# A change to a kernel

A Trainium2 kernel in raw Bass. Each change is traced through the code before it is run; then its result is given, and at the end why.

## The inputs

From the reference program:

~~~python
kernel_name = 'mk_flamingo_gated_d2_seqx_r4_040c79'
~~~

The reference program's inputs, by name, type and shape:

~~~text
x: float32 [2, 1024, 256]
ctx_768: float32 [2, 154, 192]
g_xattn: float32 [2]
g_ffn: float32 [2]
L0_xattn_Wq: float32 [256, 1024]
L0_xattn_Wk: float32 [192, 1024]
L0_xattn_Wv: float32 [192, 1024]
L0_xattn_Wo: float32 [1024, 256]
L0_xattn_bo: float32 [256]
L0_ffn_W1: float32 [8, 256, 1024]
L0_ffn_b1: float32 [8, 1024]
L0_ffn_W2: float32 [8, 512, 256]
L0_ffn_b2: float32 [8, 256]
L0_ffn_Wr: float32 [256, 8]
L0_ffn_br: float32 [8]
L1_xattn_Wq: float32 [256, 1024]
L1_xattn_Wk: float32 [192, 1024]
L1_xattn_Wv: float32 [192, 1024]
L1_xattn_Wout: float32 [1024, 256]
L1_xattn_bout: float32 [256]
L1_ffn_cn_w1: float32 [256, 256]
L1_ffn_cn_b1: float32 [256]
L1_ffn_cn_w2: float32 [256, 128]
L1_ffn_cn_b2: float32 [128]
L1_ffn_cn_w3: float32 [128, 64]
L1_ffn_cn_b3: float32 [64]
L1_ffn_cn_w4: float32 [64, 1]
L1_ffn_cn_b4: float32 [1]
L1_ffn_gc_w1: float32 [256, 128]
L1_ffn_gc_b1: float32 [128]
L1_ffn_gc_w2: float32 [128, 64]
L1_ffn_gc_b2: float32 [64]
L1_ffn_gc_w3: float32 [64, 1]
L1_ffn_gc_b3: float32 [1]
L1_ffn_adaptive_range: float32 [1]
~~~

## The kernel

This version passes the check below. Parts that the changes do not touch are left out, as marked.

~~~python
from contextlib import ExitStack
import numpy as np
import concourse.bass as bass
from concourse import mybir
F32 = mybir.dt.float32
F32R = mybir.dt.float32r
U32 = mybir.dt.uint32
ALU = mybir.AluOpType
ACT = mybir.ActivationFunctionType
AX = mybir.AxisListType
P = 128
EPS = 1e-5
class Attention:
    def __init__(self, index, heads_per_step, keys, remainder_width, scale, bodies):
        self.index = index
# ... lines 16 to 25 left out
        self.tiles = 16 * index
        self.steps = 64 * index
        self.pairs = 8 * index
        self.groups = 32 * index
def flamingo(nc, t_in, out):
    B, S, D = t_in["x"].shape
    T = B * S
    NT = T // P
    DK = D // P
    _, NKEY, DC = t_in["ctx_768"].shape
    CK = DC // 2
    KEYS = B * NKEY
    INNER = t_in["L0_xattn_Wq"].shape[1]
    NC = INNER // P
    E, _, H2 = t_in["L0_ffn_W1"].shape
    H = H2 // 2
    HK = H // P
    L0 = Attention(0, 4, NKEY, 32, 64 ** -0.5,
# ... lines 44 to 47 left out
    STEPS = 4 * NT
    GROUPS = STEPS // 2
    PAIR = 2 * P
# ... lines 51 to 56 left out
    with ExitStack() as ctx:
# ... lines 58 to 60 left out
        def sem(name):
            if name not in sems:
                sems[name] = ctx.enter_context(nc.semaphore(name))
            return sems[name]
        banks = ctx.enter_context(nc.psum_tensor("banks", [P, 8, 512], F32))
# ... lines 66 to 85 left out
        before = sb("before", [P, P])
        def split_parts(offset, **shapes):
            with ExitStack() as place:
                if offset:
                    place.enter_context(nc.sbuf_tensor("before_" + "_".join(shapes), [P, offset], F32))
                return [place.enter_context(nc.sbuf_tensor(n, shape, F32R)) for n, shape in shapes.items()]
        xT0_high, = split_parts(0, xT0_high=[P, DK, PAIR])
        xT = sb("xT", [P, DK, PAIR])
        W1_SIZE = E * DK * H2
        L1_SIZE = DK * INNER + NC * 3 * P + NC * KEYS + NC * D
        HIGH_AT = W1_SIZE - (L1_SIZE - DK * INNER)
        cw_low, = split_parts(HIGH_AT - DK * 2 * D, cw_low=[P, DK, 2 * D])
        V_high, K_high, Wo_high = split_parts(HIGH_AT, V_high=[P, NC, 3, P], K_high=[P, NC, KEYS], Wo_high=[P, NC, D])
        BLK = 4 * P
        NB = T // BLK
        CYCLES = 3
        W2_SIZE = E * HK * D
        W2_low, W2_high = split_parts(0, W2_low=[P, E, HK, D], W2_high=[P, E, HK, D])
# ... lines 104 to 112 stand in the diff
            def __init__(self, name, size):
                self.buffer, self.at = sb(name, [P, size]), 0
            def part(self, n, pattern="p n -> p n", rows=P, dt=F32, **dims):
                view = self.buffer[0:rows, self.at:self.at + n]
                self.at += n
                if dt != F32:
                    view = view.bitcast(dt)
                return view.rearrange(pattern, **dims) if dims else view
        A_SIZE = 2 * NC * 308 + 2 * NC * 3 * P + 6 * 640 + 4 * NC * P
        L1_AT = RING * DK * H2 + E * D
        X_AT = A_SIZE - 152 - 2 * DK * PAIR
        Wq_low, V_low, K_low, Wo_low = split_parts(L1_AT, Wq_low=[P, DK, INNER], V_low=[P, NC, 3, P], K_low=[P, NC, KEYS],
                                                   Wo_low=[P, NC, D])
        q_high, q_low, pT_low = split_parts(0, q_high=[P, NC, PAIR], q_low=[P, NC, PAIR], pT_low=[P, 2, 5, PAIR])
        curT_high, = split_parts(0, curT_high=[P, NB, DK, BLK])
# ... lines 128 to 138 stand in the diff
        probs = reg_a.part(2 * 640, "p (r n) -> p r n", r=2)
        q0 = reg_a.part(NC * PAIR, "p (c n) -> p c n", c=NC)
        assert reg_a.at == P0_AT
        reg_a.at = P0_AT - NC * PAIR
        xn_middle = reg_a.part((MIDDLE - EARLY) * D, "p (t d) -> p t d", d=D)
# ... lines 144 to 149 stand in the diff
        normed = reg_a.part(640)
        xn_odd0 = reg_a.part(D)
        assert reg_a.at <= A_SIZE
        reg_a.at = 2 * NC * PAIR + 10 * PAIR
# ... lines 154 to 157 left out
        reg_a.at = 0
# ... lines 159 to 164 left out
        Wq1 = reg_a.part(DK * INNER, "p (k n) -> p k n", k=DK)
# ... lines 166 to 169 left out
        reg_a.at = A_SIZE - 152
        b1 = reg_a.part(E * 2 * HK, "p (e m) -> p e m", e=E)
        reg_a.at = 0
        Wk1 = reg_a.part(2 * INNER, "p (k n) -> p k n", rows=CK, k=2)
        reg_a.at = 2 * NC * KEYS
        TURNED = KEYS - 2 * P + KEYS
        Wv1 = reg_a.part(2 * INNER, "p (k n) -> p k n", rows=CK, k=2)
        ctx_shifted = reg_a.part(2 * TURNED, "p (k n) -> p k n", rows=CK, k=2)
        assert reg_a.at <= 2 * NC * KEYS + NC * 3 * P
        reg_a.at = NB * DK * BLK
# ... lines 180 to 185 left out
        Wo0_high, Wo0_low = split_parts(0, Wo0_high=[P, NC, D], Wo0_low=[P, NC, D])
        oT_high, oT_low = split_parts(0, oT_high=[P, NC, PAIR], oT_low=[P, NC, PAIR])
        pT_high, = split_parts(4 * INNER, pT_high=[P, 2, 5, PAIR])
        curT_low, = split_parts(NC * 2 * 2 * P, curT_low=[P, NB, DK, BLK])
        actT_high, actT_low = split_parts(2 * H, actT_high=[P, RING, HK, P], actT_low=[P, RING, HK, P])
        Wq_high, = split_parts(NC * 2 * 2 * P + 10 * PAIR, Wq_high=[P, DK, INNER])
        Wq0_low, o0T_low = split_parts(4 * INNER, Wq0_low=[P, DK, INNER], o0T_low=[P, NC, PAIR])
        reg_b = Region("region_b", 8704)
        Wk = reg_b.part(2 * INNER, "p (k n) -> p k n", rows=CK, k=2)
        Wv = reg_b.part(2 * INNER, "p (k n) -> p k n", rows=CK, k=2)
        Wq = reg_b.part(DK * INNER, "p (k n) -> p k n", k=DK)
        Wo = reg_b.part(NC * D, "p (c n) -> p c n", c=NC)
        reg_b.at = 0
        xn_late = reg_b.part((NT - MIDDLE) * D, "p (t d) -> p t d", d=D)
        reg_b.at = 4 * INNER
        xn_early = reg_b.part(EARLY * D, "p (t d) -> p t d", d=D)
        JU = reg_b.buffer[:, 0:NT * D].rearrange("p (t d) -> p t d", d=D)
        reg_b.at = 0
# ... lines 204 to 209 left out
        assert reg_b.at <= NC * 2 * 2 * P + 10 * PAIR
        XT0_LOW_AT = W2_SIZE + NC * V0_WIDTH + DK * INNER
        xeT = [part.rearrange("p (r k n) -> p r k n", r=2, k=DK)
               for part in (xT.ap().rearrange("p k n -> p (k n)"), w1_region[:, XT0_LOW_AT:XT0_LOW_AT + DK * PAIR])]
        F16 = mybir.dt.float16
        reg_b.at = 2 * INNER
        in_row = reg_b.part(TOP * NT * P // 2, "p (q m) -> p q m", dt=F16, q=TOP * NT)
        assert reg_b.at <= 4 * INNER
        reg_b.at = 6 * INNER
        numbered = reg_b.part(TOP * NT * SLOTS // 2, "p (q j) -> p q j", dt=F16, q=TOP * NT)
        in_tile = reg_b.part(TOP * NT * SLOTS, "p (q j) -> p q j", q=TOP * NT)
        reg_b.at = 6 * INNER + NC * D
# ... lines 222 to 228 left out
        at = [0]
# ... lines 230 to 303 left out
        probsT_ps = banks[:, 4:6, :].rearrange("p u n -> p (u n)")
        o_ps = banks[:, 6, :]
        misc_ps = banks[:, 7, :]
        block = ctx.enter_context(nc.Block())
# ... lines 308 to 314 stand in the diff
            for name, count in names_counts:
                eng.wait_ge(sem(name), count)
        def load_keys_or_values(eng, layer, n):
            w, dst, name = (("Wk", (Wk, Wk1)[layer], "wk_in0"), ("Wv", (Wv, Wv1)[layer], "wv_in0"))[n]
# ... lines 319 to 329 left out
        def kv_units():
            units = [("k", c, 0) for c in range(NC)]
            units += [(kind, b, half) for b in range(2) for kind in "vr" for half in range(2)]
            return units
# ... lines 334 to 339 stand in the diff
                kind, a, half = kv_units()[n]
# ... lines 341 to 350 stand in the diff
                        o, l, r = bank[:, 0:KEYS], Wk[:, k, a * P:(a + 1) * P], ctxT[:, k, :]
                    else:
                        r = Wv[:, k, half * 512:(half + 1) * 512]
                        start = a * NKEY
                        l = ctxT[:, k, start:start + P] if kind == "v" else ctx_rem[:, k, a, :]
                        o = bank
                    mm = pe.matmul(o, l, r, start=(k == 0), stop=(k == 1))
                mm.then_inc(sem("kv_ps"), 1)
        def keys_of(bank, i):
            return bank[64 * i:64 * i + 64, 0:KEYS].rearrange("p (b n) -> p b n", b=2)
        def head_keys(c, i):
            return K0[64 * i:64 * i + 64, :, c, 0:NKEY]
        def whole_values(part, half):
            return part[:, half * 4:half * 4 + 4, 0:256].rearrange("p c (i n) -> p c i n", n=P)[:, :, :, 0:64]
        def rest_values(part, half, j):
            rows = slice(32 * j, 32 * (j + 1))
            return part[rows, half * 4 + j // 2:half * 4 + 4:2, 192 + j % 2 * 64:192 + j % 2 * 64 + 64]
        def rest_bank(bank, j):
            return bank[32 * j:32 * (j + 1), :].rearrange("p (g h n) -> p g h n", g=2, h=4)[:, :, j, :]
        def dve_kv(dve, L, units):
            for n in units:
                kind, a, half = kv_units()[n]
                bank = kv_bank(n)
# ... lines 374 to 403 stand in the diff
        KV1_BANKS = (7, 6) + 2 * (0, 1, 2, 3) + (7, 0) + (4, 5)
        KV1_FREE = (0, 0) + (0, 0, 0, 0, 3, 4, 5, 6) + (2, 7) + (0, 0)
        KV1_AFTER_RANK, KV1_AFTER_TOKENS = 2, 12
        def pe_kv1(pe, units):
            for n in units:
                kind, a, half = KV1_UNITS[n]
# ... lines 410 to 415 left out
                keys = slice(0, KEYS) if a % 2 else slice(TURNED - KEYS, TURNED)
                bank = banks[:, KV1_BANKS[n]]
                for k in range(2):
                    if kind == "k":
                        mm = pe.matmul(bank[:, 0:KEYS], Wk1[:, k, a * P:(a + 1) * P], ctx_shifted[:, k, keys],
                                       start=(k == 0), stop=(k == 1))
                    else:
                        left = ctxT[:, k, a * P:(a + 1) * P] if kind == "v" else ctx_rem1[:, k, :]
                        mm = pe.matmul(bank, left, Wv1[:, k, half * 512:(half + 1) * 512], start=(k == 0), stop=(k == 1))
                mm.then_inc(sem("kv1_ps"), 1)
        def act_kv1(act, units):
            for n in units:
                kind, a, half = KV1_UNITS[n]
                act.wait_ge(sem("kv1_ps"), n + 1)
                bank = banks[:, KV1_BANKS[n]]
                if kind == "k":
                    last = act.activation(K1[:, a, :], bank[:, 0:KEYS], ACT.Copy, scale=L1.scale)
                elif kind == "v":
                    last = act.copy(V1[:, half * 4:half * 4 + 4, a, :], bank.rearrange("p (c n) -> p c n", c=4))
                else:
                    act.wait_ge(sem("v_zero"), 1)
                    for j in range(2):
                        rows = slice(64 * j, 64 * j + 64)
                        last = act.copy(V1[rows, half * 4 + j:half * 4 + 4:2, 2, :],
                                        bank[rows, :].rearrange("p (g j n) -> p g j n", g=2, j=2)[:, :, j, :])
# ... lines 441 to 448 left out
        def pe_split(pe, o, left, right, start, stop):
            pe.matmul(o, left[0], right[0], start=start, stop=False)
            pe.matmul(o, left[0], right[1], start=False, stop=False)
            return pe.matmul(o, left[1], right[0], start=False, stop=stop)
        def pe_pair_x(pe, L):
            for k in range(DK):
                for r, src in enumerate((xn, xn_odds[L.index])):
                    mm = pe.transpose(misc_ps[:, k * PAIR + r * P:k * PAIR + (r + 1) * P], src[:, k * P:(k + 1) * P],
                                      ident[:])
            mm.then_inc(sem("xt2_ps"), 1)
        def pe_pair_q(pe, L, g):
            (W_high, W_low), (x_high, x_low) = Wq_parts[L.index], xT_parts[L.index]
            for u in range(2):
                cols = slice((2 * g + u) * P, (2 * g + u + 1) * P)
                for k in range(DK):
                    mm = pe_split(pe, misc_ps[:, u * PAIR:(u + 1) * PAIR], (W_high[:, k, cols], W_low[:, k, cols]),
                                  (x_high[:, k, :], x_low[:, k, :]), k == 0, k == DK - 1)
            mm.then_inc(sem("q2_ps"), 1)
        def pe_pair_scores(pe, L, n, b):
            g, rows = n // 2, slice(n % 2 * P, (n % 2 + 1) * P)
            for u in range(2):
                c, o = 2 * g + u, scores[:, n % 2, u, 0:KEYS]
                if L is L0:
                    for i in range(2):
                        half = slice(64 * i, 64 * i + 64)
                        mm = pe.matmul(scores[:, n % 2, i, u * NKEY:(u + 1) * NKEY], q0[half, c, rows], K0[half, b, c, 0:NKEY],
                                       start=True, stop=True)
                else:
                    mm = pe_split(pe, o, (q_high[:, c, rows], q_low[:, c, rows]), (K_high[:, c, :], K_low[:, c, :]),
                                  True, True)
            mm.then_inc(sem("s_ps"), 1)
        def pe_pair_probsT(pe, L, n):
            row = normed if L is L0 else probs_row[:, n % 2]
            for m in range(5):
                mm = pe.transpose(probsT_ps[:, m * P:(m + 1) * P], row[:, m * P:(m + 1) * P], ident[:])
# ... lines 484 to 500 stand in the diff
            (o_high, o_low), (W_high, W_low) = oT_parts[L.index], Wo_parts[L.index]
            rows = slice(r * P, (r + 1) * P)
            for c in chunks:
                if c == NC - 2:
                    pe.wait_ge(sem("o2_sb"), L.groups + groups_done)
                mm = pe_split(pe, bank[:, 0:D], (o_high[:, c, rows], o_low[:, c, rows]), (W_high[:, c, :], W_low[:, c, :]),
                              c == 0, c == NC - 1)
            if c == NC - 1:
                mm.then_inc(sem("y_ps"), 1)
        def pe_warm(pe, count):
            for n in range(count):
# ... lines 512 to 517 stand in the diff
                pe_warm(pe, 20)
                pe.wait_ge(sem("gathered0"), 16)
                pe_warm(pe, 16)
            pe.wait_ge(sem("xn_ready"), t0 + 2)
            pe_pair_x(pe, L)
            if L is L0:
# ... lines 524 to 529 left out
            if L is L0:
                pe.wait_ge(sem("kv_sb"), NC)
                pe.wait_ge(sem("kv_high"), NC)
# ... lines 533 to 537 left out
            if L is L0:
                pe_pair_scores(pe, L, 1, 0)
                pe_kv(pe, range(NC, KV0))
            else:
                pe.wait_ge(sem("l1_low"), 4)
            def emit(i, first, last, before=None, batch=None, after=None):
                group = g0 + 4 * i
# ... lines 545 to 556 stand in the diff
                    if not (last and n == 7) and not (first and n == 0 and L is L0):
                        if n % 2 == 1:
                            pe.wait_ge(sem("q2_sb"), g0 + 4 * i + (n + 1) // 2 + 1)
                        if not (first and n == 0):
                            pe.wait_ge(sem("p_exp"), s0 + s)
                        pe_pair_scores(pe, L, (n + 1) % 8, after if n == 7 else batch)
# ... lines 563 to 569 stand in the diff
                    if n % 2 == 0 and not (first and n in (0, 2)):
                        pe_pair_pv(pe, L, (n // 2 - 2) % 4, 1, before if n < 3 else batch)
                next_scores(0)
                transposes(0)
# ... lines 574 to 583 left out
                if not first:
                    pe.wait_ge(sem("q2_sb"), g0 + 4 * i + 4)
                    if is_body(i, 1):
                        if L is L0:
# ... lines 588 to 617 left out
                if last and L is L0:
# ... lines 619 to 625 left out
                if last and L is L0:
# ... lines 627 to 630 left out
                if not last:
                    pe.wait_ge(sem("q2_sb"), g0 + 4 * i + 5)
                    pe_pair_q(pe, L, 1)
                values(7)
# ... lines 635 to 641 stand in the diff
                pe_rows(pe, 2)
            pe_pair_pv(pe, L, 2, 1, b)
            if L is L1:
                pe_turn(pe, 0)
# ... lines 646 to 652 stand in the diff
            if L is L1:
                pe_turn(pe, 1)
            else:
                pe_logits(pe, 3)
# ... lines 657 to 660 left out
            pe_pair_out(pe, L, 1, o_ps, range(NC), GROUPS)
        def stats_of(dve, t, which, slot=None):
            into = stats[:, t, :] if slot is None else loop_stats[:, slot, :]
            dve.bn_stats(into, tile_of(x, t)).then_inc(sem(f"stats_{which}"), 1)
        def aggregate(dve, t, which, count, signal=True, slot=None):
            if count is not None:
                dve.wait_ge(sem(f"stats_{which}"), count)
            into = mean_var[:, t] if slot is None else moments[:, slot]
            a = dve.bn_aggr(into, stats[:, t, :] if slot is None else loop_stats[:, slot, :])
            if signal:
                a.then_inc(sem(f"var_{which}"), 1)
        def pool_rstd(pool, t, n, which, count, slot=None):
            at = slice(t, t + n) if isinstance(t, int) else bass.ds(t, n)
            source = mean_var[:, at] if slot is None else moments[:, slot:slot + 1]
            pool.wait_ge(sem(f"var_{which}"), count)
            pool.tensor_tensor(mean_var[:, at], source, zero_eps[:, :].unsqueeze(1).broadcast_to([P, n, 2]), ALU.add)\
# ... lines 677 to 687 left out
        def dve_normalize(dve, t, into):
            dve.tensor_scalar(into[:], tile_of(x, t), column_of(mean_var[:, :, 0], t), column_of(rstd, t),
                              ALU.subtract, ALU.mult).then_inc(sem("xn_ready"), 1)
# ... lines 691 to 699 left out
        def W2_rest(dve, piece, count):
            dve.wait_ge(sem("W2_high"), count)
            dve.tensor_tensor(tile_of(W2_low_part, piece), tile_of(W2, piece), tile_of(W2_high_part, piece).bitcast(F32),
                              ALU.subtract).then_inc(sem("W2_split"), 1)
        def add_y(dve, L, t, r, y):
            t0 = NT * L.index
            dve.wait_ge(sem("y_ps"), t0 + t + 1)
            dve.wait_ge(sem("xb_ready"), t0 + t + 1)
            dve.scalar_tensor_tensor(tile_of(x, t), y, gates[:, L.index:L.index + 1],
                                     x_biased[:, r, :], ALU.mult, ALU.add).then_inc(sem("y_done"), 1)
        def last_stats(dve, L):
            t0 = NT * L.index
# ... lines 712 to 716 left out
        def dve_pairs(dve, L):
            t0, s0, x0, g0 = L.tiles, L.steps, L.pairs, L.groups
            o0 = OUT * L.index
# ... lines 720 to 728 left out
            def pair_q_rest(count, g):
                part = slice(2 * g, 2 * g + 2)
                dve.wait_ge(sem("q2_high"), count)
                dve.tensor_tensor(q_low[:, part, :], misc_ps.rearrange("p (u n) -> p u n", u=2),
                                  q_high[:, part, :].bitcast(F32), ALU.subtract).then_inc(sem("q2_sb"), 1)
            def pair_x_rest(count):
                high, low = xT_parts[L.index]
                dve.wait_ge(sem("xt2_high"), x0 + count)
                dve.tensor_tensor(low[:], misc_ps.rearrange("p (k n) -> p k n", k=DK),
                                  high[:].bitcast(F32), ALU.subtract).then_inc(sem("xt2_sb"), 1)
            def row_max(n, s):
                dve.wait_ge(sem("s_ps"), s0 + s + 1)
                into, source = negmax[:, n % 2, 0:L.hs], scores[:, n % 2, :, 0:KEYS]
                if L is L0:
                    into, source = into.rearrange("p (u i) -> p i u", u=2), source.rearrange("p i (u n) -> p i u n", u=2)
                dve.tensor_reduce(into, source, AX.X, ALU.max, negate=True).then_inc(sem("bias_ready"), 1)
            def reciprocals(n, s):
# ... lines 746 to 756 stand in the diff
                dve.wait_ge(sem("o2_high"), g0 + group + 1)
                dve.tensor_tensor(low[:, part, :], o_ps.rearrange("p (u n) -> p u n", u=2),
                                  high[:, part, :].bitcast(F32), ALU.subtract).then_inc(sem("o2_sb"), 1)
            def part_low(n):
                raw, high, low, c = L1_PARTS[n]
                dve.wait_ge(sem("l1_high"), n + 1)
                dve.tensor_tensor(low[:, c:c + 4], raw[:, c:c + 4], high[:, c:c + 4].bitcast(F32), ALU.subtract)                    .then_inc(sem("l1_low"), 1)
            def first_layer():
# ... lines 765 to 773 left out
                dve.wait_ge(sem("Wq0_high"), 2)
                dve.tensor_tensor(Wq0_low[:, 1], Wq[:, 1], Wq0_high[:, 1].bitcast(F32), ALU.subtract)\
# ... lines 776 to 782 left out
                for n in range(NC, KV0):
# ... lines 784 to 802 left out
            if L is L0:
# ... lines 804 to 806 left out
            def emit(i, first, last, before=None, batch=None, after=None):
                for n in range(8):
# ... lines 809 to 820 left out
                    if L is L0 and is_body(i, 1) and n == 1:
                        dve.wait_ge(sem("rstd_in"), 2)
                    if not (first and n == 0 and L is L0):
# ... lines 824 to 834 left out
                    if n in (1, 3) and not last:
                        into, m = (xn, 2 * i + 2) if n == 1 else (xn_odds[L.index], 2 * i + 3)
# ... lines 837 to 839 left out
                        dve_normalize(dve, m, into)
# ... lines 841 to 852 left out
                    if first and L is L0 and n in (1, 2, 3):
# ... lines 854 to 863 left out
                    if L is L0 and batch == 1 and not isinstance(i, int) and n in (2, 4, 6):
                        W2_rest(dve, 3 * i + n // 2 - 6, 3 * i + n // 2 - 15)
                    if L is L0 and last and n > 1:
# ... lines 867 to 873 left out
            probsT_rest(7, STEPS - 1)
            o_rest(2, GROUPS - 2)
            aggregate(dve, NT - 3, "out", None, slot=1)
            if L is L0:
# ... lines 878 to 883 left out
                add_y(dve, L, NT - 1, 1, o_ps[:, 0:D])
# ... lines 885 to 896 left out
            add_y(dve, L1, NT - 1, 1, o_ps[:, 0:D])
            last_stats(dve, L1)
            halves(dve)
        L1_PARTS = [(K1, K_high, K_low, 0), (K1, K_high, K_low, 4), (V1, V_high, V_low, 0), (V1, V_high, V_low, 4),
                    (Wo1, Wo_high, Wo_low, 0), (Wo1, Wo_high, Wo_low, 4)]
        def W2_high_piece(act, piece):
            act.copy(tile_of(W2_high_part, piece), tile_of(W2, piece)).then_inc(sem("W2_high"), 1)
        def act_pairs(act, L):
            s0, x0, g0 = L.steps, L.pairs, L.groups
            def x_high(count):
                act.wait_ge(sem("xt2_ps"), x0 + count)
                act.copy(xT_parts[L.index][0][:], misc_ps.rearrange("p (k n) -> p k n", k=DK)).then_inc(sem("xt2_high"), 1)
            def pair_q_high(count, g):
                act.wait_ge(sem("q2_ps"), g0 + count)
                if L is L0:
                    act.copy(q0[:, 2 * g:2 * g + 2, :], misc_ps.rearrange("p (u n) -> p u n", u=2)).then_inc(sem("q2_sb"), 1)
                else:
                    act.copy(q_high[:, 2 * g:2 * g + 2, :], misc_ps.rearrange("p (u n) -> p u n", u=2))\
                        .then_inc(sem("q2_high"), 1)
# ... lines 916 to 922 stand in the diff
                act.copy(oT_parts[L.index][0][:, 2 * g:2 * g + 2, :], o_ps.rearrange("p (u n) -> p u n", u=2))\
                    .then_inc(sem("o2_high"), 1)
            def exponentials(n, s):
                act.wait_ge(sem("bias_ready"), s0 + s + 1)
                if L is L0 and not (isinstance(s, int) and s < 2):
                    act.wait_ge(sem("p_norm"), s - 1)
                for u in range(L.hs):
                    if L is L0:
                        into = probs[:, n % 2, 160 * u:160 * u + NKEY]
                        source = scores[:, n % 2, u % 2, u // 2 * NKEY:(u // 2 + 1) * NKEY]
                    else:
                        into, source = probs1[:, n % 2, u, 12 * u:12 * u + KEYS], scores[:, n % 2, u, 0:KEYS]
                    e = act.activation(into, source, ACT.Exp, bias=negmax[:, n % 2, u:u + 1],
                                       accum_out=sums[:, n % 2, u:u + 1])
                e.then_inc(sem("p_exp"), 1)
# ... lines 938 to 947 stand in the diff
                for k in range(DK):
                    act.copy(Wq0_high[:, k], Wq[:, k]).then_inc(sem("Wq0_high"), 1)
                    act_kv(act, L, (2 + k,))
# ... lines 951 to 959 left out
                act.wait_ge(sem("v_pads"), 1)
                act.wait_ge(sem("wo_in0"), 16)
                for n in range(NC, KV0):
                    act_kv(act, L, (n,))
                    if n in (NC + 1, NC + 5):
                        part = slice((n - NC) // 4 * NC // 2, ((n - NC) // 4 + 1) * NC // 2)
                        act.copy(Wo0_high[:, part], Wo[:, part]).then_inc(sem("Wo_high"), 1)
            def second_layer():
                act.wait_ge(sem("ey_ps"), SLOTS)
                for raw, high, low, c in L1_PARTS:
                    act.copy(high[:, c:c + 4], raw[:, c:c + 4]).then_inc(sem("l1_high"), 1)
# ... lines 971 to 975 left out
            if L is L0:
# ... lines 977 to 979 left out
            def emit(i, first, last, before=None, batch=None, after=None):
                for n in range(8):
# ... lines 982 to 984 left out
                    if not (last and n == 7) and not (first and n == 0 and L is L0):
# ... lines 986 to 994 left out
                    if L is L0 and batch == 1 and not isinstance(i, int) and n in (1, 3, 5):
                        act.wait_ge(sem("w2_in"), 16)
                        W2_high_piece(act, 3 * i + n // 2 - 5)
                    if L is L0 and last and n > 5:
                        act_rows(act, n - 6)
            pair_bodies(act, L, emit)
            if L is L0:
                probsT_high(7, STEPS - 1)
# ... lines 1003 to 1010 left out
            probsT_high(7, STEPS - 1)
# ... lines 1012 to 1021 left out
        def gate_bias(pool, layer):
            pool.wait_ge(sem("bo_in"), 16 * (layer + 1))
            pool.tensor_tensor(gated_bo[:], gated_bo[:], gates[:, layer:layer + 1].broadcast_to([P, D]), ALU.mult)\
                .then_inc(sem("gbo_ready"), 1)
        def pool_first(pool):
            def emit(i, first, last, before, batch, after):
                for n in range(8):
# ... lines 1029 to 1033 left out
                    rc = recip[:, n % 2, 0:4].unsqueeze(2)
                    pool.tensor_tensor(normed[:, 0:512].rearrange("p (j n) -> p j n", j=4), pr[:, :, 0:P],
                                       rc.broadcast_to([P, 4, P]), ALU.mult)
                    pool.tensor_tensor(normed[:, 512:640].rearrange("p (j n) -> p j n", j=4), pr[:, :, P:160],
                                       rc.broadcast_to([P, 4, 32]), ALU.mult).then_inc(sem("p_norm"), 1)
                    if first:
                        pool.wait_ge(sem("Wo_high"), 2)
                        pool.wait_ge(sem("kv_ps"), KV0)
                        pool.tensor_tensor(Wo0_low[:, n], Wo[:, n], Wo0_high[:, n].bitcast(F32), ALU.subtract)\
# ... lines 1043 to 1052 left out
            pool.wait_ge(sem("Wq0_high"), 1)
            pool.tensor_tensor(Wq0_low[:, 0], Wq[:, 0], Wq0_high[:, 0].bitcast(F32), ALU.subtract)\
# ... lines 1055 to 1058 left out
            pair_bodies(pool, L0, emit)
            pool_rstd(pool, NT - 3, 1, "out", NT - 2, slot=1)
            pool_rstd(pool, NT - 2, 2, "out", OUT)
        def pool_pairs(pool):
            t0, s0 = NT, STEPS
            def emit(i, first, last):
                for n in range(8):
                    s, t, r, g = 8 * i + n, 2 * i + n // 4, n // 4, n % 4
                    pool.wait_ge(sem("recip_ready"), s0 + s + 1)
                    rc = recip[:, n % 2, 0:2].unsqueeze(2).broadcast_to([P, 2, 320])
# ... lines 1069 to 1091 left out
        def normalized_row(dve, t):
            dve.tensor_scalar(row_of_tile(t), x[:, t, :], mean_var[:, t, 0:1], rstd[:, t:t + 1],
                              ALU.subtract, ALU.mult).then_inc(sem("xe_ready"), 1)
# ... lines 1095 to 1110 left out
        def act_rows(act, n):
# ... lines 1112 to 1114 left out
            act.copy(xeT[n % 2], banks[:, XE_BANKS[n], :].rearrange("p (r k n) -> p r k n", r=2, k=DK))\
                .then_inc(sem("xet_sb"), 1)
        def choose(dve, t0, t1):
            at, n = slice(t0, t1), t1 - t0
            for t in range(t0, t1, 4):
                dve.wait_ge(sem("logit_ps"), t + 4)
                last = dve.tensor_tensor(logits[:, t:t + 4],
                                         logit_bank(t)[:, t * E:(t + 4) * E].rearrange("p (t e) -> p t e", t=4),
                                         br[:, :].unsqueeze(1).broadcast_to([P, 4, E]), ALU.add)
# ... lines 1124 to 1131 left out
            for c in range(TOP):
                last = dve.tensor_tensor(chosen[:, c, at], iota_e[:].unsqueeze(1).broadcast_to([P, n, E]),
                                         top_atf[:, at, c].unsqueeze(2).broadcast_to([P, n, E]), ALU.is_equal)
# ... lines 1135 to 1168 left out
        def pool_routing(pool):
# ... lines 1170 to 1172 left out
            rest = KEYS - 2 * P
# ... lines 1174 to 1182 left out
        def dve_routing(dve):
# ... lines 1184 to 1189 left out
            dve.tensor_tensor(weight[:, 0, :], top[:, :, 1], top[:, :, 0], ALU.subtract).then_inc(sem("margin_ready"), 1)
# ... lines 1191 to 1243 left out
        def act_routing(act):
# ... lines 1245 to 1247 left out
            act.copy(b1, banks[:, 5, 0:E * 2 * HK].rearrange("p (e m) -> p e m", e=E)).then_inc(sem("b1_ready"), 1)
# ... lines 1249 to 1307 left out
        def pe_experts(pe):
# ... lines 1309 to 1315 left out
            def hidden(r, i):
                pe.wait_ge(sem(f"w1_in{r}"), 16 * (i + 1))
                for part in range(2):
                    for m in range(HK):
                        cols = slice(part * H + m * P, part * H + (m + 1) * P)
# ... lines 1321 to 1347 left out
        def act_experts(act):
            act.wait_ge(sem("owner_ready"), 1)
            def evacuate_x(j, r):
                act.wait_ge(sem("xgt_ps"), j + 1)
                act.copy(xgT[:, r], misc_ps[:, 0:D].rearrange("p (k n) -> p k n", k=DK)).then_inc(sem("xgt_sb"), 1)
# ... lines 1353 to 1359 left out
            def act_high(j, r, reused):
# ... lines 1361 to 1363 left out
                act.copy(actT_high[:, r], act_sum).then_inc(sem("act_high"), 1)
            def query_high(n):
                act.copy(Wq_high_parts[:, n], Wq1_parts[:, n]).then_inc(sem("query_high"), 1)
# ... lines 1367 to 1417 left out
        def pool_experts(pool):
# ... lines 1419 to 1437 left out
            def emit(i):
                for j, r in body_tiles(i):
# ... lines 1440 to 1448 left out
                    if query_part(j) is not None:
                        n = query_part(j)
                        pool.wait_ge(sem("query_high"), n + 1)
                        pool.tensor_tensor(Wq_low_parts[:, n], Wq1_parts[:, n], Wq_high_parts[:, n].bitcast(F32),
                                           ALU.subtract).then_inc(sem("query_low"), 1)
# ... lines 1454 to 1596 left out
        def act_turn(act, j):
            act.wait_ge(sem("turn_ps"), j + 1)
            act.copy(curT_high[:, j], banks[:, 2 * j:2 * j + 2, :]).then_inc(sem("turn_high"), 1)
        def act_coupling(act):
            act.wait_ge(sem("coupling_in"), 16 * LOADS)
            def uv(j, t):
                n = 4 * j + t
                act.wait_ge(sem("uv_ps"), n + 1)
                act.copy(U[:, n, :], banks[:, uv_bank(j, t), 0:D]).then_inc(sem("u_sb"), 1)
# ... lines 1606 to 1652 left out
        def first_cur(dve, t):
            dve.tensor_scalar(tile_of(cur, t), tile_of(x, t), column_of(mean_var[:, :, 0], t), column_of(rstd, t),
                              ALU.subtract, ALU.mult).then_inc(sem("cur_first"), 1)
# ... lines 1656 to 1662 left out
        def halves(dve):
# ... lines 1664 to 1669 left out
            dve.tensor_copy(gw3_wide, gw3.broadcast_to([64, P])).then_inc(sem("gw3_wide_ready"), 1)
# ... lines 1671 to 1799 left out
        def pool_coupling(pool):
            pool.wait_ge(sem("o2_ps"), 2 * GROUPS)
            for j in range(NB):
                tiles = slice(4 * j, 4 * j + 4)
                pool.wait_ge(sem("cur_first"), 4 * j + 4)
                for h in range(2):
                    src = slice(128, 256) if h == 0 else slice(0, 128)
                    half = pool.tensor_tensor(
# ... lines 1808 to 1811 left out
                half.then_inc(sem("x_turned"), 1)
# ... lines 1813 to 1967 left out
~~~

## The check

Each version is built for the chip and then run in the instruction-level simulator with its race detector on. The run must end, and the outputs must be finite and agree with the reference within bounds. A version can fail by a data race, a semaphore race, a deadlock, NaN or inf, wrong values, a read of memory that it has not written, or a refusal by the build. The simulator fills memory that was never written with NaN and refuses most reads of bytes that still belong to an earlier tile.

## Change 1, to the kernel above

~~~diff
--- before.py
+++ after.py
@@ -104,9 +104,9 @@
         W2_low_part, W2_high_part = [part[:].rearrange("p e k n -> p (e k n)").rearrange("p (t n) -> p t n", t=NT)
                                      for part in (W2_low, W2_high)]
         V0_WIDTH = 3 * 64 + P
-        V0_high0, V0_low0 = split_parts(0, V0_high0=[P, NC, V0_WIDTH], V0_low0=[P, NC, V0_WIDTH])
-        V0_high1, Wq0_high, xT0_low = split_parts(W2_SIZE, V0_high1=[P, NC, V0_WIDTH], Wq0_high=[P, DK, INNER],
-                                                  xT0_low=[P, DK, PAIR])
+        V0_first, = split_parts(0, V0_first=[P, NC, V0_WIDTH])
+        V0_second, Wq0_high, xT0_low = split_parts(W2_SIZE, V0_second=[P, NC, V0_WIDTH], Wq0_high=[P, DK, INNER],
+                                                   xT0_low=[P, DK, PAIR])
         w1_region = sb("W1", [P, W1_SIZE])
         W2 = w1_region[:, 0:W2_SIZE].rearrange("p (t n) -> p t n", t=NT)
         class Region:
@@ -128,11 +128,9 @@
         xT_high, xT_low = split_parts(X_AT, xT_high=[P, DK, PAIR], xT_low=[P, DK, PAIR])
         cw_high, = split_parts(X_AT, cw_high=[P, DK, 2 * D])
         V0_AT = 2 * NC * 308
-        V0_low1, = split_parts(V0_AT, V0_low1=[P, NC, V0_WIDTH])
         P0_AT = V0_AT + NC * V0_WIDTH + 2 * 640 + NC * PAIR
-        p0T_high, p0T_low, o0T_high = split_parts(P0_AT, p0T_high=[P, 2, 5, PAIR], p0T_low=[P, 2, 5, PAIR],
-                                                  o0T_high=[P, NC, PAIR])
-        V0 = ((V0_high0, V0_low0), (V0_high1, V0_low1))
+        o0T_high, = split_parts(P0_AT + 20 * PAIR, o0T_high=[P, NC, PAIR])
+        V0 = (V0_first, V0_second)
         reg_a = Region("region_a", A_SIZE)
         K0 = reg_a.part(2 * NC * 308, "p (b c n) -> p b c n", b=2, c=NC)
         reg_a.at = V0_AT + NC * V0_WIDTH
@@ -144,6 +142,8 @@
         assert reg_a.at <= L1_AT + DK * INNER
         reg_a.at = P0_AT + 10 * PAIR
         ctx_rows = reg_a.part(3 * DC, "p (r d) -> p r d", r=3)
+        reg_a.at = P0_AT
+        p0T = reg_a.part(10 * PAIR, "p (q m n) -> p q m n", q=2, m=5)
         reg_a.at = P0_AT + 20 * PAIR
         ctx_rem = reg_a.part(4 * P, "p (k b n) -> p k b n", rows=CK, k=2, b=2)
         reg_a.at = P0_AT + 20 * PAIR + NC * PAIR
@@ -308,7 +308,6 @@
         xn_odds = (xn_odd0, xn_odd)
         Wq_parts = ((Wq0_high, Wq0_low), (Wq_high, Wq_low))
         xT_parts = ((xT0_high, xT0_low), (xT_high, xT_low))
-        pT_parts = ((p0T_high, p0T_low), (pT_high, pT_low))
         oT_parts = ((o0T_high, o0T_low), (oT_high, oT_low))
         Wo_parts = ((Wo0_high, Wo0_low), (Wo_high, Wo_low))
         def finals(eng, *names_counts):
@@ -334,6 +333,18 @@
         KV0 = len(kv_units())
         def kv_bank(n):
             return banks[:, n % 4] if n < NC else banks[:, 4 + (n - NC) % 3]
+        def values_by(n):
+            return "kv_high" if (n - NC) % 2 == 0 else "kv_sb"
+        def values_count(n):
+            return NC + (n - NC) // 2 + 1
+        def copy_values(copy, n):
+            kind, b, half = kv_units()[n]
+            bank, into = kv_bank(n), V0[b].bitcast(F32)
+            if kind == "v":
+                return copy(whole_values(into, half), bank.rearrange("p (c i n) -> p c i n", c=4, i=2))
+            for j in range(4):
+                last = copy(rest_values(into, half, j), rest_bank(bank, j))
+            return last
         def pe_kv(pe, units):
             pe.wait_ge(sem("wk_in0"), 16)
             for n in units:
@@ -341,10 +352,11 @@
                 if n == NC:
                     pe.wait_ge(sem("wv_in0"), 16)
                     pe.wait_ge(sem("rem_ready"), 2)
-                if n >= (4 if n < NC else NC + 3):
-                    pe.wait_ge(sem("kv_sb"), n - (3 if n < NC else 2))
-                    if n < NC:
-                        pe.wait_ge(sem("kv_high"), n - 3)
+                if 4 <= n < NC:
+                    pe.wait_ge(sem("kv_sb"), n - 3)
+                    pe.wait_ge(sem("kv_high"), n - 3)
+                if n >= NC + 3:
+                    pe.wait_ge(sem(values_by(n - 3)), values_count(n - 3))
                 bank = kv_bank(n)
                 for k in range(2):
                     if kind == "k":
@@ -374,30 +386,24 @@
                 if kind == "k":
                     dve.wait_ge(sem("kv_ps"), n + 1)
                     last = dve.tensor_scalar_mul(head_keys(a, 0), keys_of(bank, 0), L.scale)
-                elif kind == "v":
-                    high, low = V0[a]
-                    dve.wait_ge(sem("kv_high"), n + 1)
-                    last = dve.tensor_tensor(whole_values(low, half), bank.rearrange("p (c i n) -> p c i n", c=4, i=2),
-                                             whole_values(high, half).bitcast(F32), ALU.subtract)
+                elif values_by(n) == "kv_sb":
+                    dve.wait_ge(sem("kv_ps"), n + 1)
+                    dve.wait_ge(sem("v_pads"), 1)
+                    last = copy_values(dve.tensor_copy, n)
                 else:
-                    high, low = V0[a]
-                    dve.wait_ge(sem("kv_high"), n + 1)
-                    for j in range(4):
-                        last = dve.tensor_tensor(rest_values(low, half, j), rest_bank(bank, j),
-                                                 rest_values(high, half, j).bitcast(F32), ALU.subtract)
+                    continue
                 last.then_inc(sem("kv_sb"), 1)
         def act_kv(act, L, units):
             for n in units:
                 kind, a, half = kv_units()[n]
                 bank = kv_bank(n)
+                if kind != "k" and values_by(n) != "kv_high":
+                    continue
                 act.wait_ge(sem("kv_ps"), n + 1)
                 if kind == "k":
                     last = act.activation(head_keys(a, 1), keys_of(bank, 1), ACT.Copy, scale=L.scale)
-                elif kind == "v":
-                    last = act.copy(whole_values(V0[a][0], half), bank.rearrange("p (c i n) -> p c i n", c=4, i=2))
                 else:
-                    for j in range(4):
-                        last = act.copy(rest_values(V0[a][0], half, j), rest_bank(bank, j))
+                    last = copy_values(act.copy, n)
                 last.then_inc(sem("kv_high"), 1)
         KV1_UNITS = [("v", 0, 0), ("v", 0, 1)] + [("k", c, 0) for c in range(NC)] + [("v", 1, 0), ("v", 1, 1)] + \
             [("r", 0, half) for half in range(2)]
@@ -484,17 +490,18 @@
             mm.then_inc(sem("pt_ps"), 1)
         def pe_pair_pv(pe, L, g, u, b):
             c = 2 * g + u
-            p_high, p_low = pT_parts[L.index]
-            for i in range(3):
-                if L is L0:
-                    m = 2 * u + i if i < 2 else 4
-                    cols = slice(64 * i, 64 * i + P) if i < 2 else slice(192, 192 + P)
-                    left = V0[b][0][:, c, cols], V0[b][1][:, c, cols]
-                else:
+            if L is L0:
+                V = V0[b].bitcast(F32)
+                for rest in range(2):
+                    for i in range(2):
+                        m, col = (4, 192 + 64 * i) if rest else (2 * u + i, 128 * i)
+                        mm = pe.matmul(o_ps[64 * i:64 * i + 64, u * PAIR:(u + 1) * PAIR], V[:, c, col:col + 64],
+                                       p0T[:, g % 2, m, :], start=(rest == 0), stop=(rest == 1))
+            else:
+                for i in range(3):
                     m = 3 * u + i if i < 2 else 2
-                    left = V_high[:, c, i, :], V_low[:, c, i, :]
-                mm = pe_split(pe, o_ps[:, u * PAIR:(u + 1) * PAIR], left, (p_high[:, g % 2, m, :], p_low[:, g % 2, m, :]),
-                              i == 0, i == 2)
+                    mm = pe_split(pe, o_ps[:, u * PAIR:(u + 1) * PAIR], (V_high[:, c, i, :], V_low[:, c, i, :]),
+                                  (pT_high[:, g % 2, m, :], pT_low[:, g % 2, m, :]), i == 0, i == 2)
             if u == 1:
                 mm.then_inc(sem("o2_ps"), 1)
         def pe_pair_out(pe, L, r, bank, chunks, groups_done):
@@ -512,6 +519,7 @@
                 pe.matmul(banks[:, 0, 0:P], ones[:], ones[:], start=True, stop=True)
         def pe_pairs(pe, L):
             t0, s0, x0, g0 = L.tiles, L.steps, L.pairs, L.groups
+            probs_turned = "pt2_high" if L is L0 else "pt2_low"
             if L is L0:
                 pe_kv(pe, range(4))
             if L is L1:
@@ -545,12 +553,12 @@
                 def transposes(n):
                     s = 8 * i + n
                     if first and n == 1 and L is L0:
-                        pe.wait_ge(sem("kv_high"), KV0)
-                        pe.wait_ge(sem("kv_sb"), KV0)
+                        pe.wait_ge(sem("kv_high"), NC + 4)
+                        pe.wait_ge(sem("kv_sb"), NC + 4)
                     if not (first and n == 0):
                         pe.wait_ge(sem("p_norm"), s0 + s)
                         if not (first and n == 1):
-                            pe.wait_ge(sem("pt2_low"), s0 + s - 1)
+                            pe.wait_ge(sem(probs_turned), s - 1)
                         pe_pair_probsT(pe, L, (n - 1) % 8)
                 def next_scores(n):
                     s = 8 * i + n
@@ -563,7 +571,7 @@
                 def values(n):
                     s = 8 * i + n
                     if n % 2 == 1 and not (first and n == 1):
-                        pe.wait_ge(sem("pt2_low"), s0 + s - 1)
+                        pe.wait_ge(sem(probs_turned), s - 1)
                         if not (first and n == 3):
                             pe.wait_ge(sem("o2_sb"), group + n // 2 - 1)
                         pe_pair_pv(pe, L, (n // 2 - 1) % 4, 0, before if n < 3 else batch)
@@ -635,7 +643,7 @@
             pair_bodies(pe, L, emit)
             b = L.bodies[-1][-1]
             pe.wait_ge(sem("p_norm"), s0 + STEPS)
-            pe.wait_ge(sem("pt2_low"), s0 + STEPS - 1)
+            pe.wait_ge(sem(probs_turned), STEPS - 1)
             pe_pair_probsT(pe, L, 7)
             if L is L0:
                 pe_logits(pe, 1)
@@ -646,7 +654,7 @@
             else:
                 pe_logits(pe, 2)
                 pe_rows(pe, 3)
-            pe.wait_ge(sem("pt2_low"), s0 + STEPS)
+            pe.wait_ge(sem(probs_turned), STEPS)
             pe.wait_ge(sem("o2_sb"), g0 + GROUPS - 1)
             for u in range(2):
                 pe_pair_pv(pe, L, 3, u, b)
@@ -746,11 +754,12 @@
                 dve.wait_ge(sem("p_exp"), s0 + s + 1)
                 dve.reciprocal(recip[:, n % 2, 0:L.hs], sums[:, n % 2, 0:L.hs]).then_inc(sem("recip_ready"), 1)
             def probsT_rest(n, s):
-                high, low = pT_parts[L.index]
+                if L is L0:
+                    return
                 dve.wait_ge(sem("pt2_high"), s0 + s + 1)
                 at = slice(n % 2 * P, (n % 2 + 1) * P)
-                dve.tensor_tensor(low[:, n // 2 % 2, :, at], probsT_ps[:, 0:640].rearrange("p (m n) -> p m n", m=5),
-                                  high[:, n // 2 % 2, :, at].bitcast(F32), ALU.subtract).then_inc(sem("pt2_low"), 1)
+                dve.tensor_tensor(pT_low[:, n // 2 % 2, :, at], probsT_ps[:, 0:640].rearrange("p (m n) -> p m n", m=5),
+                                  pT_high[:, n // 2 % 2, :, at].bitcast(F32), ALU.subtract).then_inc(sem("pt2_low"), 1)
             def o_rest(g, group):
                 high, low = oT_parts[L.index]
                 part = slice(2 * g, 2 * g + 2)
@@ -916,7 +925,7 @@
             def probsT_high(n, s):
                 act.wait_ge(sem("pt_ps"), s0 + s + 1)
                 at = slice(n % 2 * P, (n % 2 + 1) * P)
-                act.copy(pT_parts[L.index][0][:, n // 2 % 2, :, at], probsT_ps[:, 0:640].rearrange("p (m n) -> p m n", m=5))\
+                act.copy((p0T if L is L0 else pT_high)[:, n // 2 % 2, :, at], probsT_ps[:, 0:640].rearrange("p (m n) -> p m n", m=5))\
                     .then_inc(sem("pt2_high"), 1)
             def o_high(g, group):
                 act.wait_ge(sem("o2_ps"), g0 + group + 1)
@@ -938,10 +947,8 @@
             def first_layer():
                 act.wait_ge(sem("eps_ready"), 1)
                 zero = zero_eps[:, 0:1]
-                for high, low in V0:
-                    for part in (high, low):
-                        act.copy(part[:, :, 64:128], zero.unsqueeze(2).broadcast_to([P, NC, 64]))
-                        z = act.copy(part[:, :, 192:320], zero.unsqueeze(2).broadcast_to([P, NC, P]))
+                for part in V0:
+                    z = act.copy(part.bitcast(F32)[:, :, 192:320], zero.unsqueeze(2).broadcast_to([P, NC, P]))
                 z.then_inc(sem("v_pads"), 1)
                 act_kv(act, L, range(2))
                 act.wait_ge(sem("wq_in0"), 16)
~~~

### Trace

1. Hunks in order.
 - V0 storage: four F32R tensors (high and low for two batches) become `V0_first` at 0 and `V0_second` at W2_SIZE.
 - Region A: `V0_low1`, `p0T_high` and `p0T_low` go; `o0T_high` is placed at `P0_AT + 20 * PAIR`; V0 becomes a pair.
 - New F32 view `p0T` at P0_AT, 10*PAIR words.
 - `pT_parts` is removed.
 - `values_by`, `values_count` and `copy_values` are added.
 - `pe_kv` waits change on `kv_sb` and `kv_high`.
 - `dve_kv` and `act_kv` split the value units by parity.
 - `pe_pair_pv` for L0 becomes plain fp32 with 64-row outputs in `o_ps`.
 - PE waits on `pt2_low` become `probs_turned`, in four places, without s0.
 - The wait before the first transposes becomes NC + 4.
 - `probsT_rest` returns early for L0.
 - `probsT_high` writes p0T in L0.
 - `first_layer` zeroes only columns 192:320.

2. Does the new placement move a neighbour? `XT0_LOW_AT = W2_SIZE + NC * V0_WIDTH + DK * INNER` expects one V0, then Wq0_high, then xT0_low. `V0_second, Wq0_high, xT0_low = split_parts(W2_SIZE, ...)` keeps that order and those sizes. Formerly o0T_high followed two tensors of 2*5*PAIR = 10*PAIR each, so it began at P0_AT + 20*PAIR, as now. `p0T` takes exactly the old p0T_high bytes, and `reg_a.at` is set again right after it. Nothing grows.

3. Are all V0 bytes that PE reads written? PE reads columns `col:col + 64` with col = 0, 128, 192 and 256. `whole_values` cuts 0:256 into two runs of 128 and keeps the first 64 of each, giving 0:64 and 128:192. Columns 192:320 are zeroed by `act.copy(part.bitcast(F32)[:, :, 192:320], ...)`, then partly overwritten by `rest_values`. Columns 64:128 are no longer zeroed, and no new window touches them, since 128*i is 0 or 128. Closed by the column expressions.

4. Is the product right? NC = 8, because two halves of four chunks fill it. For c = 2g + u and head i, the whole part uses m = 2u + i, which is block j of `normed[:, 0:512]`. The rest part uses m = 4, four heads of 32 rows. For chunk parity u, `rest_values` fills rows 32j with j//2 = u and columns 192 + 64*(j % 2), so head i has its 32 rows at j = 2u + i and zeros elsewhere. That matches col = 192 + 64*i. The output at `64 * i` is chunk c's head i, the same rows that the padded windows gave before.

5. Do the start flags damage each other? The order is (rest 0, i 0), (rest 0, i 1), (rest 1, i 0), (rest 1, i 1). Two groups are open at once in bank 6. The Trainium skill's PSUM page says `first_mm` clears the bank only on the quadrants that the output touches, and that groups in different quadrants are independent. i = 0 has quadrants 0 and 1, i = 1 has 2 and 3. When u = 1 starts, u = 0 has already stopped, so only its bits are cleared and its data stays. All 128 partitions × 512 columns are written before `o2_ps` rises at u == 1.

6. Are the operands legal? The stationary is [128, 64] fp32, the moving [128, 256] fp32, and the output 64 partitions starting at 0 or 64, 256 columns in one bank. The TensorE page takes the column tile from the output's start partition and allows 0/32/64/96. Both sides are fp32: `V0[b].bitcast(F32)` and p0T. The bitcast is called on the tensor itself, where older lines call it on a slice such as `high[:].bitcast(F32)`. No printed line shows whether the tensor object has that method; this stays a small residual risk.

7. Do the counts of kv add up? There are NC key units and 2*2*2 = 8 value units, KV0 = 16. Every key unit raises both semaphores, so each reaches 8. Units 8, 10, 12, 14 raise `kv_high` to 12; units 9, 11, 13, 15 raise `kv_sb` to 12. PE's `NC + 4` = 12 on each is met and covers every unit.

8. Is bank reuse in `pe_kv` safe? Unit 11 takes bank 4 + 3 % 3 = 4, last used by unit 8. `values_by(8)` is kv_high and `values_count(8)` = 9, raised by ACT when unit 8 ends. Unit 12 waits kv_sb >= 9, raised by DVE for unit 9. Unit 15, the last, waits for unit 12: kv_high >= 8 + 2 + 1 = 11, raised by the third even unit. Each semaphore has one incrementing engine in the printed lines, so counts are ordered. For units 8 and 9, ACT reads bank 4 while DVE reads bank 5, so these two are no same-bank pair.

9. Can DVE overwrite pads early or read the bank early? `dve.wait_ge(sem("kv_ps"), n + 1)` covers the bank. `dve.wait_ge(sem("v_pads"), 1)` covers the zeroing; the increment sits on the second pad copy, and the PSUM page calls ScalarE a strict FIFO, with attached increments firing on completion. ACT itself waits v_pads before its own value units. No cycle appears: the pads need only `eps_ready`.

10. Skipping odd units in `act_kv` drops some ACT waits on kv_ps. Does the Wo0_high copy then meet Wk still being read? At n = NC + 1, ACT has already waited kv_ps >= NC + 1 in unit NC, so all NC key units are complete. Wo0_high occupies NC*D words at the base of region b. With D = 256 (DK*PAIR fills one bank), that is 2048 = 2*INNER, exactly Wk. Wo0_low still waits on kv_ps KV0.

11. Do the probsT waits still protect? In L0, step s of `transposes` writes `probsT_ps` for probability step s - 1, after pt2_high >= s - 1, when ACT has copied steps 0 to s - 2. ACT is now the only reader, so that is enough. For s = 3, `values(3)` waits pt2_high >= 2, covering steps 0 and 1 of group 0. The ends wait STEPS - 1 and STEPS. In L1, `pt2_low` is raised only there, so s - 1 without s0 is exact. DVE's `pt2_high` wait keeps s0 because ACT counts through both layers.

12. p0T is overwritten by ACT two groups later. Group 0 is last read by `pe_pair_pv(..., 1)` at n = 4, and the rewrite follows the transpose of step 4, at n = 5. ACT waits `pt_ps`, raised by a later PE instruction, and the TensorE page says matmuls complete in program order. The order of the calls between trips is partly left out.

13. Did DVE lose an order that other writes needed? recip parity: `reciprocals(s)` waits p_exp s + 1, and ACT's exponentials waited `p_norm` >= s - 1, so Pool has finished step s - 2. negmax: DVE passed p_exp for step s before row_max(s + 2). o_rest keeps `o2_high`. None depended on pt2_high.

14. Left-out lines might still name `pt2_low`, `pT_parts` or old kv totals, such as in `finals`; the printed lines show none.

15. Weighing: no fault is found. The riskiest access is PE's fp32 read of V0 and p0T with two open groups in bank 6. It is closed by `o_ps[64 * i:64 * i + 64, ...]` for the quadrants, and by the `NC + 4` and `probs_turned` waits for the data. The forecast is a pass, with the tensor-level bitcast and unseen uses as the remaining doubt.

Verdict before the run: it passes the check (chance of passing: 77 in 100).

### Result

The version passed the check. It also gave the right result on a Trainium2 chip.

## Why change 1 passed

A near version deadlocked:

~~~text
DeadlockException: Deadlock detected!
simulate(): machine quiescent with 41 timeline(s) still parked — deadlock:
  core 0 I-1074: parked on SemWait { wait: SyncWait { sync_type: semaphore, id: 149, ant_name: Some("recip_ready"), wait_mode: sem_ge_imm, wait_value: Some(68), wait_reg: None }, receive_overhead_ns: 35 }
  core 0 I-2799: parked on SemWait { wait: SyncWait { sync_type: semaphore, id: 154, ant_name: Some("pt_ps"), wait_mode: sem_ge_imm, wait_value: Some(66), wait_reg: None }, receive_overhead_ns: 8 }
[cut]
~~~

From that version to this one:

~~~diff
--- before.py
+++ after.py
@@ -559,5 +559,5 @@
                         pe.wait_ge(sem("p_norm"), s0 + s)
                         if not (first and n == 1):
-                            pe.wait_ge(sem(probs_turned), s0 + s - 1)
+                            pe.wait_ge(sem(probs_turned), s - 1)
                         pe_pair_probsT(pe, L, (n - 1) % 8)
                 def next_scores(n):
@@ -572,5 +572,5 @@
                     s = 8 * i + n
                     if n % 2 == 1 and not (first and n == 1):
-                        pe.wait_ge(sem(probs_turned), s0 + s - 1)
+                        pe.wait_ge(sem(probs_turned), s - 1)
                         if not (first and n == 3):
                             pe.wait_ge(sem("o2_sb"), group + n // 2 - 1)
@@ -644,5 +644,5 @@
             b = L.bodies[-1][-1]
             pe.wait_ge(sem("p_norm"), s0 + STEPS)
-            pe.wait_ge(sem(probs_turned), s0 + STEPS - 1)
+            pe.wait_ge(sem(probs_turned), STEPS - 1)
             pe_pair_probsT(pe, L, 7)
             if L is L0:
@@ -655,5 +655,5 @@
                 pe_logits(pe, 2)
                 pe_rows(pe, 3)
-            pe.wait_ge(sem(probs_turned), s0 + STEPS)
+            pe.wait_ge(sem(probs_turned), STEPS)
             pe.wait_ge(sem("o2_sb"), g0 + GROUPS - 1)
             for u in range(2):
~~~

The easiest place to break was the count in PE's waits once `probsT_rest` begins with `if L is L0: return`. From then on, in the printed code, `pt2_low` is raised only in the second layer, one per step, so it ends at STEPS = 64. `pt2_high` is still raised by ACT in both layers, so ACT's copies keep their counts from the first layer.

`probs_turned` picks `pt2_high` for L0, where s0 is 0, and `pt2_low` for L1, where s0 is 64. The near version waited for `s0 + s - 1`. In L1 the first such wait in `transposes` is at n = 2: it asked for 65, while `pt2_low` could have at most 1, from step 0. PE would then never transpose step 1.

The message fits. ACT is parked on `pt_ps` 66, which is `s0 + s + 1` for s = 1, the transpose PE never issued. Pool is parked on `recip_ready` 68, which is s = 3. PE's own parked line is cut, so its place is likely rather than named. The later waits, `s0 + STEPS - 1` and `s0 + STEPS`, asked for 127 and 128, above the 64 that the counter can reach.

This version waits for `s - 1`, `STEPS - 1` and `STEPS`, which match a counter that starts at zero in L1. The rule, that a wait must count only increments still made, comes from the code. The chip run was right too.

The trace in hindsight. Step 11 decided it: `pt2_low` is raised only in L1, so `s - 1` without s0 is exact. It reached this without the near version's message. The result settles the bitcast doubt of step 6: the build accepts `V0[b].bitcast(F32)`. It also settles step 14's doubt about left-out uses of the removed names and of the old totals, in so far as they would stop the build or the run. Steps 12 and 13 rested on call order in left-out lines: where trips follow each other in the bodies, and where `row_max` stands after `reciprocals`.

To carry over. When a change stops one layer from raising a semaphore that both layers raised, recount every wait on it in the other layer: an offset such as s0 must go with the removed increments, while a semaphore still raised in both layers keeps it.
